# A change to a kernel

A Trainium2 kernel in Tile for eight cores. Each change is traced through the code before it is run; then its result is given, and at the end why.

## The inputs

From the reference program:

~~~python
kernel_name = 'mk_prb_d1_jaxref_r8_58ccf2'
~~~

The reference program's inputs, by name, type and shape, before any split over the cores:

~~~text
L0_attn_x: bfloat16 [2, 1024, 256]
L0_attn_W_q: bfloat16 [256, 256]
L0_attn_W_k: bfloat16 [256, 64]
L0_attn_W_v: bfloat16 [256, 64]
L0_attn_W_o: bfloat16 [256, 256]
L0_ffn_Wr: bfloat16 [256, 8]
L0_ffn_Wg: bfloat16 [8, 256, 256]
L0_ffn_Wu: bfloat16 [8, 256, 256]
L0_ffn_Wd: bfloat16 [8, 256, 256]
~~~

## The kernel

This version passes the check below.

~~~python
import math
import ml_dtypes
import numpy as np
import concourse.bass as bass
from concourse import mybir
BF = mybir.dt.bfloat16
F32 = mybir.dt.float32
ACT = mybir.ActivationFunctionType
ALU = mybir.AluOpType
AX = mybir.AxisListType
S = 1024
D = 256
NH = 16
NKV = 4
HD = 16
NE = 8
LIMIT = 7.0
EPS = 1e-5
def input_shard_spec():
    return {"L0_attn_x": ("core_a", None, None)}
def rope_tables():
    pos = np.arange(S, dtype=np.float64)
    half = HD // 2
    freq = 1.0 / 10000.0 ** (np.arange(half) / half)
    ang = pos[None, :] * freq[:, None]
    c = np.repeat(np.cos(ang), 2, axis=0)
    s = np.repeat(np.sin(ang), 2, axis=0)
    csk = np.tile(np.concatenate([c, s], 0), (4, 1))
    cos = np.tile(c, (8, 1))
    sin = np.tile(s, (8, 1))
    csk2 = np.concatenate([csk, csk], 1).astype(ml_dtypes.bfloat16)
    cs = np.stack([cos, sin], 1).astype(ml_dtypes.bfloat16)
    return csk2, cs
def kernel(tc, ins, outs):
    nc = tc.nc
    x_d = ins["L0_attn_x"]
    out_d = outs[0]
    csk_np, cs_np = rope_tables()
    csk_d = nc.inline_tensor(csk_np, name="rope_k")
    cs_d = nc.inline_tensor(cs_np, name="rope_q")
    id_d = nc.inline_tensor(np.eye(128).astype(ml_dtypes.bfloat16), name="ident128")
    from contextlib import ExitStack
    with ExitStack() as st:
        const = st.enter_context(tc.sbuf_pool(name="const", bufs=1))
        work = st.enter_context(tc.sbuf_pool(name="work", bufs=3))
        epool = st.enter_context(tc.sbuf_pool(name="epool", bufs=8))
        ps = st.enter_context(tc.psum_pool(name="ps", bufs=1))
        count = [0]
        def bank(b, shape, dt=F32):
            count[0] += 1
            return ps.tile(shape, dt, offset=2048 * b, name="ps%d" % count[0])
        x_sb = const.tile([128, 8, D], BF, name="x_sb")
        cs = const.tile([128, 2, 256], BF, name="cs")
        csk = const.tile([128, S], BF, name="csk")
        pid = nc.sync.partition_id()
        off = nc.sync.snap((pid % 4) * 256)
        def load_x(b, o):
            nc.sync.dma_start(out=x_sb[:, 2 * b:2 * b + 2, :], in_=x_d[0, bass.ds(o, 256), :].rearrange("(t p) d -> p t d", p=128))
        load_x(0, off)
        offs = [off] + [nc.sync.snap(((pid + b) % 4) * 256) for b in range(1, 4)]
        load_x(1, offs[1])
        nc.sync.dma_start(out=cs[:], in_=cs_d[:, :, bass.ds(off, 256)])
        nc.sync.dma_start(out=csk[:], in_=csk_d[:, bass.ds(off, S)])
        load_x(2, offs[2])
        load_x(3, offs[3])
        wq = const.tile([128, 2, D], BF, name="wq")
        wk = const.tile([128, 2, 64], BF, name="wk")
        wv = const.tile([128, 2, 64], BF, name="wv")
        wr = const.tile([128, 2, NE], BF, name="wr")
        wo = const.tile([128, 2, D], BF, name="wo")
        ident = const.tile([128, 128], BF, name="ident")
        kp = "(k p) n -> p k n"
        nc.scalar.dma_start(out=wq[:], in_=ins["L0_attn_W_q"].rearrange(kp, p=128))
        nc.scalar.dma_start(out=wk[:], in_=ins["L0_attn_W_k"].rearrange(kp, p=128))
        nc.scalar.dma_start(out=ident[:], in_=id_d[:, :])
        nc.scalar.dma_start(out=wv[:], in_=ins["L0_attn_W_v"].rearrange(kp, p=128))
        nc.scalar.dma_start(out=wr[:], in_=ins["L0_ffn_Wr"].rearrange(kp, p=128))
        wg = const.tile([128, NE, 2, D], BF, name="wg")
        wu = const.tile([128, NE, 2, D], BF, name="wu")
        wd = const.tile([128, NE, 2, D], BF, name="wd")
        ek = "e (k p) n -> p e k n"
        for e0 in range(0, NE, 2):
            for w, nm in ((wg, "L0_ffn_Wg"), (wu, "L0_ffn_Wu"), (wd, "L0_ffn_Wd")):
                nc.sync.dma_start(out=w[:, e0:e0 + 2], in_=ins[nm][e0:e0 + 2].rearrange(ek, p=128))
        nc.sync.dma_start(out=wo[:], in_=ins["L0_attn_W_o"].rearrange(kp, p=128))
        eps_t = const.tile([128, 1], F32, name="eps_t")
        ones = const.tile([128, 128], BF, name="ones")
        vaug = const.tile([128, 8, NKV, HD + 1], BF, name="vaug")
        wqa = const.tile([128, 2, NH, 2, HD], BF, name="wqa")
        wqb = const.tile([128, 2, NH, 2, HD], BF, name="wqb")
        wkx = const.tile([128, 2, NKV, 2, HD], BF, name="wkx")
        stats = const.tile([128, 8, 6], F32, name="stats")
        mv = const.tile([128, 8, 2], F32, name="mv")
        rstd = const.tile([128, 8], F32, name="rstd")
        nmr = const.tile([128, 8], F32, name="nmr")
        xn = const.tile([128, 8, D], BF, name="xn")
        xnT = const.tile([128, 2, S], BF, name="xnT")
        xT = const.tile([128, 2, 256], BF, name="xT")
        kk = const.tile([128, S], BF, name="kk")
        qq = const.tile([128, 4, 256], BF, name="qq")
        lg = const.tile([128, 2, NE], F32, name="lg")
        wgt = const.tile([128, 2, NE], BF, name="wgt")
        wbc = const.tile([128, NE, 256], BF, name="wbc")
        act_t = const.tile([128, 2, NE, 2, 128], BF, name="act_t")
        fin = const.tile([128, 2, D], BF, name="fin")
        attn = const.tile([128, 2, NH, HD], BF, name="attn")
        every = const.tile([128, 2, 8, D], BF, name="every")
        def prep_weights():
            nc.gpsimd.memset(eps_t[:], EPS)
            nc.gpsimd.memset(ones[:], 1.0)
            nc.gpsimd.memset(vaug[:, :, :, HD:HD + 1], 1.0)
            wqa_v = wqa[:].rearrange("p k h u d -> p (k h) u d")
            wq_h = wq[:].rearrange("p k (h d) -> p (k h) d", d=HD).unsqueeze(2).to_broadcast([128, 2 * NH, 2, HD])
            nc.scalar.copy(out=wqa_v, in_=wq_h)
            wqb_v = wqb[:].rearrange("p k h u (i two) -> p (k h) u i two", two=2)
            wq_p = wq[:].rearrange("p k (h i two) -> p (k h) i two", two=2, i=8)
            for u in range(2):
                nc.gpsimd.tensor_copy(out=wqb_v[:, :, u, :, 1], in_=wq_p[:, :, :, 0])
                nc.vector.tensor_scalar(out=wqb_v[:, :, u, :, 0], in0=wq_p[:, :, :, 1], scalar1=-1.0, scalar2=None, op0=ALU.mult)
            wkx_v = wkx[:].rearrange("p k h u d -> p (k h) u d")
            wkx_p = wkx[:].rearrange("p k h u (i two) -> p (k h) u i two", two=2)
            wk_h = wk[:].rearrange("p k (h d) -> p (k h) d", d=HD)
            wk_p = wk[:].rearrange("p k (h i two) -> p (k h) i two", two=2, i=8)
            nc.vector.tensor_copy(out=wkx_v[:, :, 0, :], in_=wk_h)
            nc.vector.tensor_scalar(out=wkx_p[:, :, 1, :, 0], in0=wk_p[:, :, :, 1], scalar1=-1.0, scalar2=None, op0=ALU.mult)
            nc.vector.tensor_copy(out=wkx_p[:, :, 1, :, 1], in_=wk_p[:, :, :, 0])
        def ln_stats(t):
            nc.vector.bn_stats(out=stats[:, t, :], in_=x_sb[:, t, :])
        def ln_aggr(t):
            nc.vector.bn_aggr(out=mv[:, t, :], in_=stats[:, t, :])
        def ln_sqrt(t0, t1):
            nc.scalar.activation(rstd[:, t0:t1], mv[:, t0:t1, 1], ACT.Sqrt, bias=eps_t[:], scale=1.0)
        def ln_rstd(t0, t1):
            nc.vector.reciprocal(rstd[:, t0:t1], rstd[:, t0:t1])
            nc.vector.scalar_tensor_tensor(nmr[:, t0:t1], mv[:, t0:t1, 0], -1.0, rstd[:, t0:t1], ALU.mult, ALU.mult)
        def ln_norm(eng, t):
            if eng is nc.scalar:
                eng.activation(xn[:, t, :], x_sb[:, t, :], ACT.Identity, bias=nmr[:, t:t + 1], scale=rstd[:, t:t + 1])
            else:
                eng.tensor_scalar(out=xn[:, t, :], in0=x_sb[:, t, :], scalar1=rstd[:, t:t + 1], scalar2=nmr[:, t:t + 1], op0=ALU.mult, op1=ALU.add)
        def transposes(b, dst, src, tiles, eng):
            n = len(tiles)
            pt = bank(b, [128, 2, n, 128], BF)
            for j, t in enumerate(tiles):
                for k in range(2):
                    nc.tensor.transpose(pt[:, k, j, :], src[:, t, k * 128:(k + 1) * 128], ident[:])
            view = pt[:].rearrange("p k t c -> p k (t c)")
            if eng is nc.scalar:
                eng.copy(out=dst, in_=view)
            else:
                eng.tensor_copy(out=dst, in_=view)
        def kproj(b, c0, n):
            pk = bank(b, [128, n])
            for k in range(2):
                nc.tensor.matmul(pk[:], wkx[:, k].rearrange("p h u d -> p (h u d)"), xnT[:, k, c0:c0 + n], start=(k == 0), stop=(k == 1))
            return lambda: nc.vector.tensor_tensor(kk[:, c0:c0 + n], pk[:], csk[:, c0:c0 + n], ALU.mult)
        def vproj(b, t0, n):
            pv = bank(b, [128, n, 64])
            for t in range(n):
                for k in range(2):
                    nc.tensor.matmul(pv[:, t, :], xnT[:, k, (t0 + t) * 128:(t0 + t + 1) * 128], wv[:, k, :], start=(k == 0), stop=(k == 1))
            return lambda: nc.scalar.copy(out=vaug[:, t0:t0 + n, :, 0:HD], in_=pv[:].rearrange("p t (g d) -> p t g d", d=HD))
        def qproj(b, h, second):
            pq = bank(b, [128, 4, 128])
            src = wqb if second else wqa
            for rep in range(4):
                for k in range(2):
                    lhsT = src[:, k, rep * 4:rep * 4 + 4].rearrange("p h u d -> p (h u d)")
                    nc.tensor.matmul(pq[:, rep, :], lhsT, xnT[:, k, h * 128:(h + 1) * 128], start=(k == 0), stop=(k == 1))
            q = work.tile([128, 4, 128], BF, tag="q%d" % second, bufs=2, name="q%d" % second)
            tab = cs[:, 1 if second else 0, h * 128:(h + 1) * 128].unsqueeze(1).to_broadcast([128, 4, 128])
            return q, lambda: nc.vector.tensor_tensor(q[:], pq[:], tab, ALU.mult)
        def qadd(h, qa, qb):
            nc.vector.tensor_tensor(qq[:, :, h * 128:(h + 1) * 128], qa[:], qb[:], ALU.add)
        def router_logits(b):
            prt = bank(b, [128, 3, NE])
            for t in range(2):
                for k in range(2):
                    nc.tensor.matmul(prt[:, t, :], xT[:, k, t * 128:(t + 1) * 128], wr[:, k, :], start=(k == 0), stop=(k == 1))
            for k in range(2):
                nc.tensor.matmul(prt[:, 2, :], ones[:], wr[:, k, :], start=(k == 0), stop=(k == 1))
            rt = const.tile([128, 3, NE], F32, name="rt")
            mx = const.tile([128, 2, 8], F32, name="mx")
            negm = const.tile([128, 2], F32, name="negm")
            nm1 = const.tile([128, 2], F32, name="nm1")
            nc.vector.tensor_copy(out=rt[:], in_=prt[:])
            nc.vector.tensor_scalar(out=negm[:], in0=mv[:, 0:2, 0], scalar1=-1.0, scalar2=None, op0=ALU.mult)
            for t in range(2):
                nc.vector.scalar_tensor_tensor(lg[:, t, :], rt[:, 2, :], negm[:, t:t + 1], rt[:, t, :], ALU.mult, ALU.add)
            nc.vector.tensor_tensor(lg[:], lg[:], rstd[:, 0:2].unsqueeze(2).to_broadcast([128, 2, NE]), ALU.mult)
            for t in range(2):
                nc.vector.max(out=mx[:, t, :], in_=lg[:, t, :])
            nc.vector.tensor_scalar(out=nm1[:], in0=mx[:, :, 0], scalar1=-1.0, scalar2=None, op0=ALU.mult)
            return mx, nm1
        def router_exp(nm1):
            ex = const.tile([128, 2, NE], F32, name="ex")
            for t in range(2):
                nc.scalar.activation(ex[:, t, :], lg[:, t, :], ACT.Exp, bias=nm1[:, t:t + 1], scale=1.0)
            return ex
        def router_weights(mx, ex):
            msk = const.tile([128, 2, NE], F32, name="msk")
            den2 = const.tile([128, 2], F32, name="den2")
            for t in range(2):
                nc.vector.scalar_tensor_tensor(msk[:, t, :], lg[:, t, :], mx[:, t, 1:2], ex[:, t, :], ALU.is_ge, ALU.mult)
            nc.vector.tensor_reduce(out=den2[:], in_=msk[:], axis=AX.X, op=ALU.add)
            nc.vector.reciprocal(den2[:], den2[:])
            nc.vector.tensor_tensor(wgt[:], msk[:], den2[:].unsqueeze(2).to_broadcast([128, 2, NE]), ALU.mult)
        def w_broadcast(b, e0):
            pw = bank(b, [128, 2, 256])
            for e in range(2):
                for t in range(2):
                    nc.tensor.matmul(pw[:, e, t * 128:(t + 1) * 128], wgt[:, t, e0 + e:e0 + e + 1].to_broadcast([128, 128]), ident[:], start=True, stop=True)
            nc.vector.tensor_scalar(out=wbc[:, e0:e0 + 2, :], in0=pw[:], scalar1=0.5, scalar2=None, op0=ALU.mult)
        def ffn_mm(p):
            h, e = divmod(p, NE)
            gu = bank(7, [128, 2, 2, 128])
            for m, w in enumerate((wg, wu)):
                for c in range(2):
                    for k in range(2):
                        nc.tensor.matmul(gu[:, m, c, :], w[:, e, k, c * 128:(c + 1) * 128], xnT[:, k, h * 128:(h + 1) * 128], start=(k == 0), stop=(k == 1))
            return gu
        def ffn_evac(p, gu):
            g = work.tile([128, 2, 2, 128], BF, tag="gu", name="gu_sb")
            nc.vector.tensor_copy(out=g[:], in_=gu[:])
            return g
        def ffn_tanh(g):
            t = work.tile([128, 2, 128], F32, tag="t", name="t")
            nc.scalar.activation(t[:], g[:, 0], ACT.Tanh, scale=0.5)
            return t
        def ffn_post(p, g, t, eng):
            h, e = divmod(p, NE)
            a = work.tile([128, 2, 128], BF, tag="a", name="a")
            nc.vector.scalar_tensor_tensor(a[:], t[:], 1.0, g[:, 0], ALU.add, ALU.mult)
            nc.vector.tensor_scalar(out=a[:], in0=a[:], scalar1=2 * LIMIT, scalar2=-2 * LIMIT, op0=ALU.min, op1=ALU.max)
            uw = work.tile([128, 2, 128], BF, tag="uw", name="uw")
            wb = wbc[:, e, h * 128:(h + 1) * 128].unsqueeze(1).to_broadcast([128, 2, 128])
            eng.tensor_tensor(uw[:], g[:, 1], wb, ALU.mult)
            eng.tensor_tensor(act_t[:, h, e], a[:], uw[:], ALU.mult)
        DS = D - HD
        def down(p, o):
            h, e = divmod(p, NE)
            for c in range(2):
                nc.tensor.matmul(o, act_t[:, h, e, c, :], wd[:, e, c, 0:DS], start=False, stop=True, skip_group_check=True)
        def scores(s):
            h, kt = divmod(s, 8)
            bufs = [bank(2 * ((2 * s + j) % 3), [128, 2, 512]) for j in range(2)]
            for g in range(4):
                p0 = 32 * g
                nc.tensor.matmul(bufs[g // 2][:, g % 2, :], kk[p0:p0 + 32, kt * 128:(kt + 1) * 128], qq[p0:p0 + 32, :, h * 128:(h + 1) * 128], start=True, stop=True)
            return bufs
        def expo(sc):
            e = epool.tile([128, 2, 4, 128], BF, tag="e", name="e")
            nc.scalar.activation(e[:].rearrange("p g r q -> p (g r q)"), sc[:].rearrange("p g q -> p (g q)"), ACT.Exp, scale=0.25)
            return e
        def av_step(step, e, av):
            kt, pair = divmod(step % 16, 2)
            for gi in range(2):
                g = 2 * pair + gi
                for rep in range(4):
                    hd = rep * 4 + g
                    nc.tensor.matmul(av[:, hd * (HD + 1):(hd + 1) * (HD + 1)], e[:, gi, rep, :], vaug[:, kt, g, :], start=(step % 16 == 0 and gi == 0 and rep == 0), stop=True, skip_group_check=True)
        NA = NH * (HD + 1)
        def attn_norm(h, av):
            view = av[:, 0:NA].rearrange("p (n d) -> p n d", d=HD + 1)
            rec = work.tile([128, NH], F32, tag="rec", name="rec")
            nc.vector.reciprocal(rec[:], view[:, :, HD])
            nc.vector.tensor_tensor(attn[:, h], view[:, :, 0:HD], rec[:].unsqueeze(2).to_broadcast([128, NH, HD]), ALU.mult)
        def attn_out(h, av, b1, b2):
            o = av[:, NA:512]
            def tail_columns():
                o2 = bank(b2, [128, HD])
                for e in range(NE):
                    for c in range(2):
                        nc.tensor.matmul(o2[:], act_t[:, h, e, c, :], wd[:, e, c, DS:D], start=(e == 0 and c == 0), stop=False)
                return o2
            o2 = tail_columns() if b1 != b2 else None
            pt = bank(b1, [128, 2, 128], BF)
            flat = attn[:, h].rearrange("p n d -> p (n d)")
            for k in range(2):
                nc.tensor.transpose(pt[:, k, :], flat[:, k * 128:(k + 1) * 128], ident[:])
            aT = work.tile([128, 2, 128], BF, tag="aT", name="aT")
            nc.vector.tensor_copy(out=aT[:], in_=pt[:])
            for k in range(2):
                nc.tensor.matmul(o, aT[:, k, :], wo[:, k, 0:DS], start=False, stop=True, skip_group_check=True)
            o2 = o2 or tail_columns()
            for k in range(2):
                nc.tensor.matmul(o2[:], aT[:, k, :], wo[:, k, DS:D], start=False, stop=(k == 1))
            nc.vector.tensor_tensor(fin[:, h, 0:DS], o, x_sb[:, h, 0:DS], ALU.add)
            nc.vector.tensor_tensor(fin[:, h, DS:D], o2[:], x_sb[:, h, DS:D], ALU.add)
        def exchange(h):
            with tc.collective(replica_groups=[list(range(8))], shared_outs=[every[:, h]], sems=1) as cc:
                (recv,) = cc.sems
                cc.remote_dma_broadcast_einops(every[:, h], fin[:, h], remote_sem=recv, repeat="R p f -> S p R f")
                cc.wait_inc(recv, 16, acquire=[every[:, h]])
            nc.sync.dma_start(out=out_d.rearrange("b (r t p) d -> t p (b r) d", p=128, t=2)[h], in_=every[:, h])
        E = mybir.EngineType
        with tc.manual_schedule(engines={E.PE, E.Activation, E.DVE, E.Pool}):
            prep_weights()
            ln_stats(0)
            ln_aggr(0)
            ln_sqrt(0, 1)
            ln_stats(1)
            ln_aggr(1)
            ln_rstd(0, 1)
            ln_norm(nc.vector, 0)
            transposes(4, xnT[:, :, 0:128], xn, [0], nc.scalar)
            ln_stats(2)
            ln_stats(3)
            k0 = kproj(5, 0, 128)
            qa, qam = qproj(6, 0, 0)
            qb, qbm = qproj(7, 0, 1)
            ln_aggr(2)
            ln_aggr(3)
            ln_sqrt(1, 4)
            k0()
            qam()
            ln_rstd(1, 4)
            for t in range(1, 4):
                ln_norm(nc.scalar, t)
            qbm()
            qadd(0, qa, qb)
            sc = scores(0)
            for t in range(4, 8):
                ln_stats(t)
            for t in range(4, 8):
                ln_aggr(t)
            ln_sqrt(4, 8)
            ln_rstd(4, 8)
            for t in range(4, 8):
                ln_norm(nc.gpsimd, t)
            transposes(4, xnT[:, :, 128:512], xn, [1, 2, 3], nc.vector)
            km = kproj(5, 128, 384)
            km()
            es = {}
            es[0] = expo(sc[0])
            vm = vproj(6, 0, 4)
            vm()
            qa, qam = qproj(7, 1, 0)
            qam()
            qb, qbm = qproj(6, 1, 1)
            qbm()
            qadd(1, qa, qb)
            es[1] = expo(sc[1])
            sc = scores(1)
            transposes(7, xT[:], x_sb, [0, 1], nc.vector)
            transposes(6, xnT[:, :, 512:1024], xn, [4, 5, 6, 7], nc.vector)
            mx, nm1 = router_logits(7)
            km = kproj(7, 512, 512)
            km()
            ex = router_exp(nm1)
            router_weights(mx, ex)
            vm = vproj(6, 4, 4)
            vm()
            gu = ffn_mm(0)
            g = ffn_evac(0, gu)
            t = ffn_tanh(g)
            pend = (0, g, t)
            w_broadcast(6, 0)
            w_broadcast(7, 2)
            w_broadcast(6, 4)
            w_broadcast(7, 6)
            sched = {w: w + 1 for w in range(0, 8)}
            sched.update({w: w for w in range(9, 16)})
            av = None
            done = 0
            for w in range(0, 16):
                if w > 0:
                    es[2 * w] = expo(sc[0])
                    if w == 8:
                        av_step(15, es[15], av)
                        attn_norm(0, av)
                    elif w != 9:
                        av_step(2 * w - 1, es[2 * w - 1], av)
                p = sched.get(w)
                gu = ffn_mm(p) if p is not None else None
                if pend is not None:
                    ffn_post(*pend, nc.gpsimd if pend[0] < 8 else nc.vector)
                if w > 0:
                    nsc = scores(w + 1) if w < 15 else None
                    es[2 * w + 1] = expo(sc[1])
                    sc = nsc
                if w == 0:
                    av = bank(6, [128, 512])
                    av_step(0, es[0], av)
                elif w == 8:
                    attn_out(0, av, 7, 7)
                    exchange(0)
                elif w == 9:
                    av = bank(6, [128, 512])
                    for s_ in (16, 17, 18):
                        av_step(s_, es[s_], av)
                else:
                    av_step(2 * w, es[2 * w], av)
                if pend is not None and w != 8:
                    down(pend[0], av[:, NA:512])
                held = pend if w == 8 else None
                if w == 9:
                    down(8, av[:, NA:512])
                if gu is not None:
                    g = ffn_evac(p, gu)
                    t = ffn_tanh(g)
                    pend = (p, g, t)
                else:
                    pend = None
            av_step(31, es[31], av)
            if pend is not None:
                ffn_post(*pend, nc.vector)
                down(pend[0], av[:, NA:512])
            attn_norm(1, av)
            attn_out(1, av, 0, 2)
            exchange(1)
~~~

## The check

Each version is built for the chip and then run in the instruction-level simulator with its race detector on. The run must end, and the outputs must be finite and agree with the reference within bounds. A version can fail by a data race, a semaphore race, a deadlock, NaN or inf, wrong values, a read of memory that it has not written, or a refusal by the build. The simulator fills memory that was never written with NaN and refuses most reads of bytes that still belong to an earlier tile. Tile gives a tile its slot at its first write; tiles of one tag take their slots in the order in which the code first writes them, while other ready work may be reordered; a deadlock over slots is found when the kernel is built. The race detector takes semaphore waits and drains, with what follows from them, as order. Queue order serves between TensorE's matmuls and transposes, except in the row-tile case below; on another engine it does not order a compute instruction's write after an earlier compute instruction's read, whatever the distance. It also counts as data races, when nothing orders them, two engines on one PSUM bank and 32-partition quadrant, reads included; two matmuls from different row tiles of one tiling mode into one bank and quadrant; and two Pool instructions in which different Q7 cores both read or both write the same 16 partitions, the cores being counted from each operand's start partition. A wait on an engine's compute instruction covers its earlier compute instructions. Most reads of SBUF or PSUM bytes last written under another tensor's name are refused, padding included.

## Change 1, to the kernel above

~~~diff
--- before.py
+++ after.py
@@ -42,8 +42,8 @@
     from contextlib import ExitStack
     with ExitStack() as st:
         const = st.enter_context(tc.sbuf_pool(name="const", bufs=1))
-        work = st.enter_context(tc.sbuf_pool(name="work", bufs=3))
-        epool = st.enter_context(tc.sbuf_pool(name="epool", bufs=8))
+        work = st.enter_context(tc.sbuf_pool(name="work", bufs=4))
+        epool = st.enter_context(tc.sbuf_pool(name="epool", bufs=14))
         ps = st.enter_context(tc.psum_pool(name="ps", bufs=1))
         count = [0]
         def bank(b, shape, dt=F32):
@@ -58,11 +58,10 @@
             nc.sync.dma_start(out=x_sb[:, 2 * b:2 * b + 2, :], in_=x_d[0, bass.ds(o, 256), :].rearrange("(t p) d -> p t d", p=128))
         load_x(0, off)
         offs = [off] + [nc.sync.snap(((pid + b) % 4) * 256) for b in range(1, 4)]
-        load_x(1, offs[1])
+        for b in range(1, 4):
+            load_x(b, offs[b])
         nc.sync.dma_start(out=cs[:], in_=cs_d[:, :, bass.ds(off, 256)])
         nc.sync.dma_start(out=csk[:], in_=csk_d[:, bass.ds(off, S)])
-        load_x(2, offs[2])
-        load_x(3, offs[3])
         wq = const.tile([128, 2, D], BF, name="wq")
         wk = const.tile([128, 2, 64], BF, name="wk")
         wv = const.tile([128, 2, 64], BF, name="wv")
@@ -84,7 +83,7 @@
                 nc.sync.dma_start(out=w[:, e0:e0 + 2], in_=ins[nm][e0:e0 + 2].rearrange(ek, p=128))
         nc.sync.dma_start(out=wo[:], in_=ins["L0_attn_W_o"].rearrange(kp, p=128))
         eps_t = const.tile([128, 1], F32, name="eps_t")
-        ones = const.tile([128, 128], BF, name="ones")
+        ones = const.tile([128, 512], BF, name="ones")
         vaug = const.tile([128, 8, NKV, HD + 1], BF, name="vaug")
         wqa = const.tile([128, 2, NH, 2, HD], BF, name="wqa")
         wqb = const.tile([128, 2, NH, 2, HD], BF, name="wqb")
@@ -108,6 +107,8 @@
         def prep_weights():
             nc.gpsimd.memset(eps_t[:], EPS)
             nc.gpsimd.memset(ones[:], 1.0)
+            junk = const.tile([128, 1], F32, name="junk")
+            nc.scalar.activation(junk[:], eps_t[:], ACT.Sqrt)
             nc.gpsimd.memset(vaug[:, :, :, HD:HD + 1], 1.0)
             wqa_v = wqa[:].rearrange("p k h u d -> p (k h) u d")
             wq_h = wq[:].rearrange("p k (h d) -> p (k h) d", d=HD).unsqueeze(2).to_broadcast([128, 2 * NH, 2, HD])
@@ -159,7 +160,7 @@
             for t in range(n):
                 for k in range(2):
                     nc.tensor.matmul(pv[:, t, :], xnT[:, k, (t0 + t) * 128:(t0 + t + 1) * 128], wv[:, k, :], start=(k == 0), stop=(k == 1))
-            return lambda: nc.scalar.copy(out=vaug[:, t0:t0 + n, :, 0:HD], in_=pv[:].rearrange("p t (g d) -> p t g d", d=HD))
+            return lambda: nc.vector.tensor_copy(out=vaug[:, t0:t0 + n, :, 0:HD], in_=pv[:].rearrange("p t (g d) -> p t g d", d=HD))
         def qproj(b, h, second):
             pq = bank(b, [128, 4, 128])
             src = wqb if second else wqa
@@ -178,7 +179,7 @@
                 for k in range(2):
                     nc.tensor.matmul(prt[:, t, :], xT[:, k, t * 128:(t + 1) * 128], wr[:, k, :], start=(k == 0), stop=(k == 1))
             for k in range(2):
-                nc.tensor.matmul(prt[:, 2, :], ones[:], wr[:, k, :], start=(k == 0), stop=(k == 1))
+                nc.tensor.matmul(prt[:, 2, :], ones[:, 0:128], wr[:, k, :], start=(k == 0), stop=(k == 1))
             rt = const.tile([128, 3, NE], F32, name="rt")
             mx = const.tile([128, 2, 8], F32, name="mx")
             negm = const.tile([128, 2], F32, name="negm")
@@ -205,15 +206,18 @@
             nc.vector.tensor_reduce(out=den2[:], in_=msk[:], axis=AX.X, op=ALU.add)
             nc.vector.reciprocal(den2[:], den2[:])
             nc.vector.tensor_tensor(wgt[:], msk[:], den2[:].unsqueeze(2).to_broadcast([128, 2, NE]), ALU.mult)
-        def w_broadcast(b, e0):
-            pw = bank(b, [128, 2, 256])
-            for e in range(2):
-                for t in range(2):
-                    nc.tensor.matmul(pw[:, e, t * 128:(t + 1) * 128], wgt[:, t, e0 + e:e0 + e + 1].to_broadcast([128, 128]), ident[:], start=True, stop=True)
-            nc.vector.tensor_scalar(out=wbc[:, e0:e0 + 2, :], in0=pw[:], scalar1=0.5, scalar2=None, op0=ALU.mult)
-        def ffn_mm(p):
+        w_dram = st.enter_context(tc.tile_pool(name="dram", bufs=1, space=bass.MemoryType.DRAM)).tile([NE, 256], BF, name="w_dram")
+        def w_broadcast(b):
+            pw = bank(b, [NE, 256])
+            for t in range(2):
+                nc.tensor.matmul(pw[:, t * 128:(t + 1) * 128], wgt[:, t, :], ident[:], start=True, stop=True)
+            wT = const.tile([NE, 256], BF, name="wT")
+            nc.vector.tensor_scalar(out=wT[:], in0=pw[:], scalar1=0.5, scalar2=None, op0=ALU.mult)
+            nc.sync.dma_start(out=w_dram[:, :], in_=wT[:])
+            nc.sync.dma_start(out=wbc[:], in_=w_dram[:, :].unsqueeze(0).to_broadcast([128, NE, 256]))
+        def ffn_mm(p, b=7):
             h, e = divmod(p, NE)
-            gu = bank(7, [128, 2, 2, 128])
+            gu = bank(b, [128, 2, 2, 128])
             for m, w in enumerate((wg, wu)):
                 for c in range(2):
                     for k in range(2):
@@ -296,116 +300,138 @@
         E = mybir.EngineType
         with tc.manual_schedule(engines={E.PE, E.Activation, E.DVE, E.Pool}):
             prep_weights()
+            warm = bank(0, [128, 512])
+            for _ in range(11):
+                nc.tensor.matmul(warm[:], ones[:, 0:128], ones[:], start=True, stop=True)
             ln_stats(0)
             ln_aggr(0)
             ln_sqrt(0, 1)
             ln_stats(1)
-            ln_aggr(1)
             ln_rstd(0, 1)
             ln_norm(nc.vector, 0)
             transposes(4, xnT[:, :, 0:128], xn, [0], nc.scalar)
+            ln_aggr(1)
             ln_stats(2)
+            ln_aggr(2)
             ln_stats(3)
+            ln_aggr(3)
+            ln_sqrt(1, 4)
+            ln_stats(4)
+            ln_rstd(1, 4)
+            for t in range(1, 4):
+                ln_norm(nc.scalar, t)
             k0 = kproj(5, 0, 128)
             qa, qam = qproj(6, 0, 0)
             qb, qbm = qproj(7, 0, 1)
-            ln_aggr(2)
-            ln_aggr(3)
-            ln_sqrt(1, 4)
+            ln_stats(5)
             k0()
-            qam()
-            ln_rstd(1, 4)
-            for t in range(1, 4):
-                ln_norm(nc.scalar, t)
-            qbm()
-            qadd(0, qa, qb)
-            sc = scores(0)
-            for t in range(4, 8):
-                ln_stats(t)
+            ln_stats(6)
+            ln_stats(7)
             for t in range(4, 8):
                 ln_aggr(t)
             ln_sqrt(4, 8)
+            transposes(4, xnT[:, :, 128:512], xn, [1, 2, 3], nc.scalar)
+            qam()
+            qbm()
+            qadd(0, qa, qb)
             ln_rstd(4, 8)
             for t in range(4, 8):
                 ln_norm(nc.gpsimd, t)
-            transposes(4, xnT[:, :, 128:512], xn, [1, 2, 3], nc.vector)
+            es = {}
+            sc = scores(0)
+            es[0] = expo(sc[0])
             km = kproj(5, 128, 384)
             km()
-            es = {}
-            es[0] = expo(sc[0])
             vm = vproj(6, 0, 4)
             vm()
-            qa, qam = qproj(7, 1, 0)
+            es[1] = expo(sc[1])
+            sc = scores(1)
+            transposes(7, xnT[:, :, 512:1024], xn, [4, 5, 6, 7], nc.vector)
+            km = kproj(6, 512, 512)
+            km()
+            es[2] = expo(sc[0])
+            gu = ffn_mm(0)
+            transposes(6, xT[:], x_sb, [0, 1], nc.vector)
+            g = ffn_evac(0, gu)
+            es[3] = expo(sc[1])
+            sc = scores(2)
+            mx, nm1 = router_logits(6)
+            t = ffn_tanh(g)
+            ex = router_exp(nm1)
+            p0 = (0, g, t)
+            vm = vproj(6, 4, 4)
+            vm()
+            gu = ffn_mm(1)
+            es[4] = expo(sc[0])
+            router_weights(mx, ex)
+            w_broadcast(6)
+            g = ffn_evac(1, gu)
+            qa, qam = qproj(6, 1, 0)
             qam()
+            es[5] = expo(sc[1])
+            sc = scores(3)
+            t = ffn_tanh(g)
+            p1 = (1, g, t)
             qb, qbm = qproj(6, 1, 1)
             qbm()
             qadd(1, qa, qb)
-            es[1] = expo(sc[1])
-            sc = scores(1)
-            transposes(7, xT[:], x_sb, [0, 1], nc.vector)
-            transposes(6, xnT[:, :, 512:1024], xn, [4, 5, 6, 7], nc.vector)
-            mx, nm1 = router_logits(7)
-            km = kproj(7, 512, 512)
-            km()
-            ex = router_exp(nm1)
-            router_weights(mx, ex)
-            vm = vproj(6, 4, 4)
-            vm()
-            gu = ffn_mm(0)
-            g = ffn_evac(0, gu)
-            t = ffn_tanh(g)
-            pend = (0, g, t)
-            w_broadcast(6, 0)
-            w_broadcast(7, 2)
-            w_broadcast(6, 4)
-            w_broadcast(7, 6)
-            sched = {w: w + 1 for w in range(0, 8)}
-            sched.update({w: w for w in range(9, 16)})
+            gu = ffn_mm(2)
+            evac = (2, gu)
             av = None
-            done = 0
-            for w in range(0, 16):
-                if w > 0:
-                    es[2 * w] = expo(sc[0])
-                    if w == 8:
-                        av_step(15, es[15], av)
-                        attn_norm(0, av)
-                    elif w != 9:
-                        av_step(2 * w - 1, es[2 * w - 1], av)
-                p = sched.get(w)
-                gu = ffn_mm(p) if p is not None else None
-                if pend is not None:
-                    ffn_post(*pend, nc.gpsimd if pend[0] < 8 else nc.vector)
-                if w > 0:
-                    nsc = scores(w + 1) if w < 15 else None
-                    es[2 * w + 1] = expo(sc[1])
-                    sc = nsc
-                if w == 0:
+            todo = list(range(6))
+            posts = [p0, p1]
+            downs = []
+            for w in range(3, 16):
+                es[2 * w] = expo(sc[0])
+                if w == 3:
                     av = bank(6, [128, 512])
-                    av_step(0, es[0], av)
-                elif w == 8:
+                elif w == 9:
+                    attn_norm(0, av)
+                eng = nc.vector if w in (10, 11, 12, 15) else nc.gpsimd
+                for item in posts:
+                    ffn_post(*item, eng)
+                    downs.append(item[0])
+                posts = []
+                if evac is not None:
+                    g = ffn_evac(*evac)
+                for s_ in todo[:3]:
+                    av_step(s_, es[s_], av)
+                todo = todo[3:]
+                if w == 15:
+                    gu = ffn_mm(15, 0)
+                nsc = scores(w + 1) if w < 15 else None
+                es[2 * w + 1] = expo(sc[1])
+                sc = nsc
+                if evac is not None:
+                    posts.append((evac[0], g, ffn_tanh(g)))
+                if w == 10:
+                    av = bank(6, [128, 512])
+                todo += [2 * w, 2 * w + 1]
+                if w not in (8, 9):
+                    for s_ in todo[:2]:
+                        av_step(s_, es[s_], av)
+                    todo = todo[2:]
+                if w == 8:
+                    pass
+                while downs and (downs[0] < 8) == (w < 10) and w != 9:
+                    down(downs.pop(0), av[:, NA:512])
+                if w == 9:
+                    while downs and downs[0] < 8:
+                        down(downs.pop(0), av[:, NA:512])
                     attn_out(0, av, 7, 7)
                     exchange(0)
-                elif w == 9:
-                    av = bank(6, [128, 512])
-                    for s_ in (16, 17, 18):
-                        av_step(s_, es[s_], av)
+                if w < 15:
+                    gu = ffn_mm(w)
+                    evac = (w, gu)
                 else:
-                    av_step(2 * w, es[2 * w], av)
-                if pend is not None and w != 8:
-                    down(pend[0], av[:, NA:512])
-                held = pend if w == 8 else None
-                if w == 9:
-                    down(8, av[:, NA:512])
-                if gu is not None:
-                    g = ffn_evac(p, gu)
-                    t = ffn_tanh(g)
-                    pend = (p, g, t)
-                else:
-                    pend = None
-            av_step(31, es[31], av)
-            if pend is not None:
-                ffn_post(*pend, nc.vector)
-                down(pend[0], av[:, NA:512])
+                    evac = (15, gu)
+            for s_ in todo:
+                av_step(s_, es[s_], av)
+            g = ffn_evac(*evac)
+            t = ffn_tanh(g)
             attn_norm(1, av)
-            attn_out(1, av, 0, 2)
+            for item in posts + [(15, g, t)]:
+                ffn_post(*item, nc.vector)
+                down(item[0], av[:, NA:512])
+            attn_out(1, av, 4, 2)
             exchange(1)
~~~

### Trace

1. The diff, hunk by hunk.
 - `work` goes from 3 to 4 slots and `epool` from 8 to 14 slots of 2 KiB.
 - The `load_x` DMAs are regrouped ahead of `cs` and `csk`.
 - `ones` widens to [128, 512]; `junk` plus one Sqrt are new.
 - `vproj` evacuates on DVE instead of ACT.
 - The router uses `ones[:, 0:128]`.
 - `w_broadcast` now goes through PSUM [8, 256], `wT`, the DRAM tile `w_dram` and a broadcast DMA into `wbc`.
 - `ffn_mm` takes a bank argument.
 - The schedule gains warm-up matmuls on bank 0, a new prologue, and a loop from w = 3 with the queues `todo`, `posts` and `downs`; `attn_out(1, av, 4, 2)` replaces banks 0 and 2.

2. Space: `epool` grows by 12 KiB. The three weight tiles are 8 KiB each, `act_t` and `every` are 8 KiB each, and the rest are smaller. The total is far below the roughly 208 KiB usable, so no byte sum is needed.

3. New names. `junk` is written by `nc.scalar.activation(junk[:], eps_t[:], ACT.Sqrt)`; its input comes from `nc.gpsimd.memset(eps_t[:], EPS)` in front, and nobody reads `junk`. `warm` reads `ones`, memset over all 512 columns, and fills exactly bank 0 (512 fp32). It is never read, and `scores(0)` takes banks 0-1 later in the same PE stream.

4. Is the DRAM route sound? `pw[:, t*128:...]` is `wgt[:, t, :]`.T @ ident, shape [8, 128], bank 6. DVE scales it into `wT`, one DMA stores it to `w_dram`, and the next reads it with 128 as outer dimension and step 0. The Skill's DMA page says two DMAs are not ordered by their queue, so a semaphore is needed. `w_dram` is a pool tile, so the write and the read are a tracked RAW pair and get that wait. A source may repeat. `wbc[p, e, c]` = 0.5·weight of token c, as before. Closed.

5. Layer norm order. `ln_sqrt(1, 4)` follows `ln_aggr(1)`, `(2)` and `(3)`; `ln_rstd(1, 4)` follows it, then the three ACT norms, then the transposes of tiles 1 to 3. `ln_sqrt(4, 8)` follows four aggregates. Every `mv`, `rstd` and `nmr` column is written before it is read.

6. PSUM banks in the prologue; could a new tile be written before an old one's last reader?
 - Bank 4: the first `pt` is copied by ACT, then the second `pt`, then `scores(1)[0]` on 4-5.
 - Bank 5: `k0()` comes before `kproj(5, 128, 384)`, and `km()` before `scores(1)`.
 - Bank 6: `qam`, `vm`, `km`, the `xT` copy, `rt`, `vm`, `wT`, `qam` and `qbm` each come before the next tile there.
 - Bank 7: `qbm` before the transposes of tiles 4 to 7, their copy before `ffn_mm(0)`, each evacuation before the next `ffn_mm`.
 - Scores: s=2 takes banks 2 and 4 after `es[1]` and `es[2]`; s=3 takes 0 and 2 after `es[3]` and `es[4]`.
No cycle appears.

7. Loop, w = 3. `todo` = [0..5]. `av` = bank 6 is new; steps 0, 1, 2 run, step 0 with start=True. Then `todo` = [3,4,5,6,7], steps 3 and 4 run, leaving [5,6,7]. `posts` held 0 and 1, so `down(0)` and `down(1)` go into columns 272 to 511. Their bits were cleared by step 0, so the first write overwrites and the second adds. Eight `e` tiles are live at most, within 14 slots.

8. w = 4: steps 5, 6, 7, then 8, 9; `todo` is empty; `down(2)`. Likewise w = 5, 6, 7 run 10-11, 12-13, 14-15, with `down(3)`, `down(4)`, `down(5)`. All 16 steps of the first half are issued by w = 7.

9. w = 8: `todo` starts empty and becomes [16, 17]; `if w not in (8, 9)` holds them. `ffn_post` handled 6, so `down(6)` goes into the old `av`. `ffn_mm(8)` closes the trip.

10. w = 9: `attn_norm(0, av)` is issued first and reads columns 0 to 271, still right. Then comes `for s_ in todo[:3]: av_step(s_, es[s_], av)`. Does anything hold it at w = 9? The guard `w not in (8, 9)` stands only on the second group. `todo[:3]` is [16, 17], and `av` is still the first half's tile, since the new one comes at `if w == 10: av = bank(6, [128, 512])`. So step 16 goes into the old bank 6.

11. What does step 16 do there? `start=(step % 16 == 0 and gi == 0 and rep == 0)` is true: 16 % 16 = 0. The Skill's PSUM page states that such a matmul clears the bits of the whole 2 KiB bank in every quadrant it writes; M is 128, so all four. Columns 272 to 511 keep the data of experts 0 to 6 but lose their bits. `down(7)` follows on the in-order PE: its first matmul overwrites those columns, its second adds. The sum of experts 0 to 6 is gone for 240 of 256 output columns. `attn_out(0, ...)` adds only the projection, `fin[:, 0, 0:DS]` takes it, and `exchange(0)` sends it. Nothing raises an error; the values are finite. The remaining 16 columns come from `tail_columns`, which recomputes every expert on its own bank and stays right.

12. w = 10: `todo` is [18, 19], again issued into the old tile before the new `av`. Then the new tile on bank 6 gets steps 20 and 21 with start=False, as 20 % 16 = 4. No later step has 16 as a multiple, so no matmul clears the new tile's bits. Physically the columns 0 to 271 still hold steps 16 to 19 with their bits set, so attention of the second half may even add up. Columns 272 to 511 hold the first half's `o` with bits set, so `down(8)` adds onto it: the second half's output carries the first half's residue.

13. Is that accumulation a refused read of another tile's bytes? The operands of `down` and `av_step` do not name PSUM as an input, and the later readers `attn_norm(1, av)` and `o` read bytes rewritten under the new name. Whether the accumulate itself counts as a read is not shown by the printed lines; this is the main rival.

14. Tail. At w = 15 `ffn_mm(15, 0)` takes bank 0 after `es[30]` read it; the evacuation of 14 from bank 7 came earlier in that trip. `attn_out(1, av, 4, 2)` takes bank 2 after `es[31]` and bank 4 after `es[29]`. `todo` ends empty, and `downs` 8 to 14 all drain by w = 15 and the final loop. No hang is seen. Step 16 on PE writes after the DVE read of `attn_norm(0)` within a tracked tile, so no race.

15. Forecast. The fault at w = 9 is certain on every schedule: a start flag wipes the bits of the expert sum, and the second half then builds on stale columns. Seven of eight experts missing, each token using its top two, changes most tokens well past rounding. Wrong values are expected, with a stale-tile refusal at w = 10 as the lesser possibility.

Verdict before the run: it gives wrong values (chance of passing: 4 in 100).

### Result

The version read memory that it had not written, or went out of bounds.

~~~text
concourse.bass_interp.WorkerFailure: Worker process crashed during simulation: 1 (exit code 1), 2 (exit code 1), 3 (exit code 1), 4 (exit code 1), 5 (exit code 1), 6 (exit code 1), 7 (exit code 1), 8 (exit code 1)
Worker 1 raised RuntimeError: Attempt to read data for psum tensor ps54_885 (id: 54) accessed memory that's potentially conflicting with
- ps28_444 (line 51, id: 28)
(The other workers' errors are in this exception's `raised`, and on stderr.)
~~~

## Trying a fix

Steps 10 and 12 found it: counting `bank` calls, ps28 is the `av` of w = 3 and ps54 that of w = 10, both bank 6. Steps 16 to 18 wrote ps28, so ps54 never gets a start. Step 16 must open ps54.

~~~diff
--- before.py
+++ after.py
@@ -384,5 +384,5 @@
             for w in range(3, 16):
                 es[2 * w] = expo(sc[0])
-                if w == 3:
+                if w in (3, 10):
                     av = bank(6, [128, 512])
                 elif w == 9:
@@ -395,7 +395,8 @@
                 if evac is not None:
                     g = ffn_evac(*evac)
-                for s_ in todo[:3]:
-                    av_step(s_, es[s_], av)
-                todo = todo[3:]
+                if w != 9:
+                    for s_ in todo[:3]:
+                        av_step(s_, es[s_], av)
+                    todo = todo[3:]
                 if w == 15:
                     gu = ffn_mm(15, 0)
@@ -405,6 +406,4 @@
                 if evac is not None:
                     posts.append((evac[0], g, ffn_tanh(g)))
-                if w == 10:
-                    av = bank(6, [128, 512])
                 todo += [2 * w, 2 * w + 1]
                 if w not in (8, 9):
~~~

At w = 9 nothing touches ps28 but `down(7)` and the output projection. At w = 10 the new tile exists first; step 16 starts it, 17 to 20 follow, then `down(8)`. Step 21 runs at w = 11, and `todo` is empty after w = 15. Six `e` tiles wait at most, within 14 slots. The remaining risk is a fault in the DRAM route or the tail that the crash hid. Chance of passing: 86 in 100.

The patched version passed the check.

The run confirms the refusal gone and values within bounds; the patched version was not run on a chip. The patch cures the fault. Steps 16 and 17 no longer run at w = 9, and steps 18 and 19 no longer run before the new tile at w = 10. Holding both groups until after the late `av` would also do. Corrections: "Steps 16 to 18 wrote ps28": 16 to 19 did. "nothing touches ps28": `attn_norm` and `fin` read it. "Six `e` tiles": seven wait at w = 3.

## Why change 1 failed

The PSUM page's rule decides: without a start flag, a matmul adds where the bit is set. Adding needs the old bytes, and the check refuses bytes last written under another tensor's name. Before the change, `av = bank(6, [128, 512])` at w == 9 stood directly before steps 16, 17 and 18. A chip would be harmed: the expert sums would be wrong, as steps 11 and 12 of the trace say (not run).

The trace in hindsight. Steps 10 to 12 found the lines; steps 13 and 15 went wrong. Step 13 said that `down` and `av_step` "do not name PSUM as an input" and left open whether accumulation is a read. The rule quoted in step 11 comes with its partner: without a start flag, a set bit means old data plus new, which needs the old data. Step 12 had already established that bits were set and that no start flag followed, so the refusal followed from the check's own text.

Step 15 then ranked wrong values first, although those show only when finished outputs are compared, while the refusal stops the run at w = 10.

The wiping of the expert sum is gone from the patched version too: at w = 9 no `av_step` is issued, and step 16 starts the new tile at w = 10.

To carry over. When a reworked loop delays accumulating matmuls through a queue, check that the step carrying the start flag is issued after the new PSUM tile is bound. If it is not, the flag clears bits under the old tile, and the new tile's matmuls without a start flag add onto the old tile's bytes wherever the bits are set, which this checker refuses as a read.
